# A change to a kernel

A Trainium2 kernel in raw Bass. Each change is traced through the code before it is run; then its result is given, and at the end why.

## The inputs

From the reference program:

~~~python
kernel_name = 'mk_flamingo_gated_d4_seqx_r4_3864b2'
~~~

The reference program's inputs, by name, type and shape:

~~~text
x: float32 [8, 256, 512]
ctx_2048: float32 [8, 256, 512]
g_xattn: float32 [4]
g_ffn: float32 [4]
L0_xattn_w: float32 [512]
L0_xattn_u: float32 [512]
L0_ffn_w_gate_up: float32 [2816, 512]
L0_ffn_w_down: float32 [512, 1408]
L0_ffn_norm_weight: float32 [512]
L1_xattn_Wq: float32 [512, 512]
L1_xattn_Wg: float32 [512, 512]
L1_xattn_bg: float32 [512]
L1_xattn_Wkv: float32 [1024, 512]
L1_xattn_Wo: float32 [512, 512]
L1_ffn_ln_gamma: float32 [512]
L1_ffn_ln_beta: float32 [512]
L1_ffn_spline_bases: float32 [64, 8, 16]
L1_ffn_spline_slopes: float32 [64, 8, 16]
L1_ffn_output_scale: float32 [64]
L2_xattn_time_decay: float32 [512]
L2_xattn_time_first: float32 [512]
L2_ffn_router_w: float32 [8, 512]
L2_ffn_down_w: float32 [8, 16, 512]
L2_ffn_up_w: float32 [8, 512, 16]
L3_xattn_decay: float32 []
L3_xattn_W_in: float32 [512, 512]
L3_xattn_b_in: float32 [512]
L3_xattn_W_out: float32 [512, 512]
L3_xattn_b_out: float32 [512]
L3_xattn_gamma: float32 [512]
L3_xattn_beta: float32 [512]
L3_ffn_Wq: float32 [512, 512]
L3_ffn_keys: float32 [4, 128, 2, 64]
L3_ffn_e_down: float32 [4096, 512]
L3_ffn_e_up: float32 [4096, 512]
~~~

## The kernel

This version passes the check below. Parts that the changes do not touch are left out, as marked.

~~~python
from contextlib import ExitStack
import concourse.bass as bass
from concourse import mybir
ALU = mybir.AluOpType
ACT = mybir.ActivationFunctionType
F32 = mybir.dt.float32
BF16 = mybir.dt.bfloat16
U32 = mybir.dt.uint32
AX = mybir.AxisListType
P = 128
B, T, D = 8, 256, 512
N = B * T
NT = N // P
DC = D // P
TB = T // P
# ... lines 16 to 19 left out
def here(i, h):
    return 2 * i + h + 3
def before(i, h):
    return 2 * i + h + 1
def both(i):
    return 2 * i + 4
class Phase:
# ... lines 27 to 29 left out
    def sb(self, name, shape, dt=F32):
        return self.ctx.enter_context(self.nc.sbuf_tensor(f"{self.name}_{name}", shape, dt))
    def ps(self, name, shape, dt=F32):
        return self.ctx.enter_context(self.nc.psum_tensor(f"{self.name}_{name}", shape, dt))
    def sem(self, name):
        s = self.ctx.enter_context(self.nc.semaphore(f"{self.name}_{name}"))
        self.sems.append(s)
        return s
    def pair_sem(self, name):
        s = self.sem(name)
        self.pairs.append(s)
        return s
# ... lines 42 to 52 left out
def row_stats(dve, stats, m, var, w1, w2, step, at):
    dve.tensor_tensor(w1, stats[:, :, 1], stats[:, :, 4], ALU.add).then_inc(step, 1)
    dve.tensor_tensor(w2, stats[:, :, 1], stats[:, :, 4], ALU.subtract).then_inc(step, 1)
# ... lines 56 to 62 left out
def rsqrt(dve, act_ask, act_said, asked, out, a, root, w, step, at):
    dve.wait_ge(step, at)
    dve.sem_inc(act_ask, 1)
    dve.wait_ge(act_said, asked)
    dve.reciprocal(out, root).then_inc(step, 1)
# ... lines 68 to 76 left out
def setup_phase(nc, R, A):
    ph = Phase(nc, "setup")
    g = ph.sb("g", [P, 8])
    x_in, g_in = [ph.sem(f"x_in{k}") for k in range(4)], ph.sem("g_in")
    zeroed, made, gated, stated = ph.sem("zeroed"), ph.sem("made"), ph.sem("gated"), ph.sem("stated")
    X, ident, identb, ones, tg, stats = R["X"], R["ident"], R["identb"], R["ones"], R["tg"], R["stats"]
    block = ph.start()
    QT = NT // 4
    @block.sync
    def _(sp):
        for k in range(4):
            sp.dma_start(X[:, k * QT:(k + 1) * QT, :],
                         A["x"].rearrange("(t p) c -> p t c", p=P)[:, k * QT:(k + 1) * QT, :]).then_inc(x_in[k], 16)
        sp.dma_start(g[:, 0:4], A["g_xattn"].partition_broadcast(P)).then_inc(g_in, 16)
        sp.dma_start(g[:, 4:8], A["g_ffn"].partition_broadcast(P)).then_inc(g_in, 16)
    @block.gpsimd
    def _(pool):
        pool.memset(ident[:, :], 0.0).then_inc(zeroed, 1)
        pool.memset(ones[:, :], 1.0).then_inc(made, 1)
        pool.memset(R["magic"][:, 0:1], MAGIC)
        pool.memset(R["magic"][:, 1:2], -MAGIC)
        pool.wait_ge(zeroed, 1)
        pool.affine_select(out=ident[:, :], in_=ident[:, :], compare_op=ALU.not_equal, fill=1.0, base=0,
                           pattern=[[-1, P]], channel_multiplier=1).then_inc(made, 1)
    @block.scalar
    def _(act):
        act.wait_ge(g_in, 32)
        act.activation(tg[:, :], g[:, :], ACT.Tanh).then_inc(gated, 1)
    @block.vector
    def _(dve):
        dve.wait_ge(made, 2)
        dve.tensor_copy(identb[:, :], ident[:, :]).then_inc(stated, 1)
        for k in range(4):
            dve.wait_ge(x_in[k], 16)
# ... lines 111 to 131 stand in the diff
    xn_ready, xn_used, k_ready = ph.pair_sem("xn_ready"), ph.pair_sem("xn_used"), ph.pair_sem("k_ready")
    o_ready, da_ready, de_ready, dg_ready, gc_ready = (ph.pair_sem(n) for n in ("o_ready", "da", "de", "dg", "gc"))
    a_ready, e_ready, g_ready, ev_ready = (ph.pair_sem(n) for n in ("a_ready", "e_ready", "g_ready", "ev_ready"))
# ... lines 135 to 141 stand in the diff
                     allow_slow_non_contiguous=True).then_inc(wu_in, 16)
# ... lines 143 to 184 stand in the diff
                    last = act.activation(a[h][:, c, :], a[h][:, c, :], ACT.Exp, bias=w[:, c:c + 1])
                last.then_inc(a_ready, 1)
                act.wait_ge(de_ready, here(i, h))
# ... lines 188 to 218 stand in the diff
        dve.wait_ge(step, n)
        dve.tensor_scalar(var[:, :], var[:, :], LN_EPS, None, ALU.add).then_inc(step, 1)
        n = rsqrt(dve, asked, rooted, 1, rstd[:, :], var[:, :], root[:, :], w1[:, :], step, n + 1)
        for h in range(2):
            dve.memset(o[h][:, :, 0:1], NEG).then_inc(step, 1)
            dve.memset(p[h][:, :, 0:1], 0.0).then_inc(step, 1)
            dve.memset(q[h][:, :, 0:1], 0.0).then_inc(step, 1)
        dve.wait_ge(wu_in, 32)
        if negate_exp:
            dve.wait_ge(w_ready, 1)
# ... lines 229 to 245 stand in the diff
                last.then_inc(o_ready, 1)
            for h in range(2):
                dve.wait_ge(o_ready, here(i, h))
                dve.tensor_tensor(a[h][:, :, :], o[h][:, :, 0:T], o[h][:, :, 1:T + 1], ALU.subtract).then_inc(da_ready, 1)
                dve.tensor_tensor(e[h][:, :, :], kT[h][:, :, :], o[h][:, :, 1:T + 1], ALU.subtract).then_inc(de_ready, 1)
            for h in range(2):
                dve.wait_ge(dg_ready, here(i, h))
# ... lines 253 to 290 stand in the diff
                dve.wait_ge(x_ready, here(i, h))
                for j in range(TB):
# ... lines 293 to 298 stand in the diff
    F = A["L0_ffn_w_downT"].shape[0]
    FC = F // P
    wgu, wd = ph.sb("wgu", [P, DC, 2 * F]), ph.sb("wd", [P, FC, D])
    junk = ph.sb("junk", [P, 2 * F], BF16)
    sums, tot, scale = ph.sb("sums", [P, DC + 1]), ph.sb("tot", [P, 2]), ph.sb("scale", [P, 2])
    s_ps = ph.ps("s_ps", [P, DC + 1])
    wgu_in, wd_in = [ph.sem(f"wgu_in{c}") for c in range(DC)], ph.sem("wd_in")
    summed, d_summed, added, step = ph.sem("summed"), ph.sem("d_summed"), ph.sem("added"), ph.sem("step")
    scaled, clipped, done = ph.sem("scaled"), ph.sem("clipped"), ph.sem("done")
    block = ph.start()
    parts = [(wgu[:, c, :], wgu_q[:, c, :], 0) for c in range(DC)] + [(wd[:, :, :], wd_q[:, :, :], 1)]
    @block.sync
    def _(sp):
        for c in range(DC):
            sp.dma_start(wgu[:, c, :], A["L0_ffn_w_gate_upT"][c * P:(c + 1) * P, :]).then_inc(wgu_in[c], 16)
        sp.dma_start(wd[:, :, :], A["L0_ffn_w_downT"].rearrange("(f p) n -> p f n", p=P)).then_inc(wd_in, 16)
    @block.tensor
    def _(pe):
        pe.wait_ge(summed, DC)
        pe.wait_ge(d_summed, 1)
        pe.matmul(s_ps[:, :], lhsT=R["ones"][:, :], rhs=sums[:, :], start=True, stop=True).then_inc(added, 1)
    @block.scalar
    def _(act):
        for c in range(DC):
            act.wait_ge(wgu_in[c], 16)
            if c:
                act.wait_ge(summed, c)
            act.activation(junk[:, :], wgu[:, c, :], ACT.Abs, accum_out=sums[:, c:c + 1]).then_inc(summed, 1)
        act.wait_ge(step, 5)
        for w, _, k in parts:
            act.activation(w, w, ACT.Identity, scale=scale[:, k:k + 1], bias=R["magic"][:, 0:1]).then_inc(scaled, 1)
        for n, (w, q, _) in enumerate(parts):
            act.wait_ge(clipped, n + 1)
# ... lines 332 to 338 left out
    def _(dve):
        dve.wait_ge(wd_in, 16)
        dve.tensor_reduce(sums[:, DC:DC + 1], wd[:, :, :].rearrange("p f n -> p (f n)"), AX.X, ALU.add,
                          apply_absolute_value=True).then_inc(d_summed, 1)
        dve.wait_ge(added, 1)
        dve.tensor_reduce(tot[:, 0:1], s_ps[:, 0:DC], AX.X, ALU.add).then_inc(step, 1)
        dve.tensor_copy(tot[:, 1:2], s_ps[:, DC:DC + 1]).then_inc(step, 1)
# ... lines 346 to 349 left out
        dve.reciprocal(scale[:, :], unit[:, 0:2]).then_inc(step, 1)
    ph.end()
def bitnet_phase(nc, R, A, wgu_q, wd_q, unit, gate):
    ph = Phase(nc, "L0f")
    X, identb, tg, stats, magic = R["X"], R["identb"], R["tg"], R["stats"], R["magic"]
    F = wd_q.shape[1] * P
    FC = F // P
    NP = NT // 2
    CH = [(j, min(512, F - j)) for j in range(0, F, 512)]
    NCH = len(CH)
    m, var, r1, r2, root, w1, w2 = (ph.sb(n, [P, NT]) for n in ("m", "var", "r1", "r2", "root", "w1", "w2"))
    nw = ph.sb("nw", [P, D])
    def two(n, shape, dt=F32):
        return [ph.sb(f"{n}{h}", shape, dt) for h in range(2)]
    xn, xq, xqT = two("xn", [P, D]), two("xq", [P, D], BF16), two("xqT", [P, DC, P], BF16)
    s = two("s", [P, 8])
    rl, hid = two("rl", [P, 512]), two("hid", [P, F])
    hq, hqT = two("hq", [P, F], BF16), two("hqT", [P, FC, P], BF16)
    x_ps = ph.ps("x_ps", [P, DC, P], BF16)
    g_ps, u_ps = [ph.ps(f"g_ps{k}", [P, 512]) for k in range(2)], [ph.ps(f"u_ps{k}", [P, 512]) for k in range(2)]
    h_ps = [ph.ps(f"h_ps{k}", [P, 8, P], BF16) for k in range(2)]
    o_ps = ph.ps("o_ps", [P, D])
    nw_in, step, asked, rooted = ph.sem("nw_in"), ph.sem("step"), ph.sem("asked"), ph.sem("rooted")
    xn_ready, xw_ready, am_ready, ac_ready, ar_ready, as_ready = (ph.pair_sem(n) for n in ("xn", "xw", "am", "ac", "ar", "as"))
    xm_ready, xq_ready, x_turned, xqT_ready = (ph.pair_sem(n) for n in ("xm", "xq", "x_turned", "xqT"))
    gu_ready, rl_ready, sq_ready, hid_ready = (ph.pair_sem(n) for n in ("gu", "rl", "sq", "hid"))
    hm_ready, c3_ready, hc_ready, hr_ready, hs_ready, hk_ready, hq_ready = (ph.pair_sem(n) for n in ("hm", "c3", "hc", "hr", "hs", "hk", "hq"))
    h_turned, hqT_ready, o_ready, x_ready, st_ready = (ph.pair_sem(n) for n in ("h_turned", "hqT", "o", "x", "st"))
# ... lines 378 to 382 left out
    def _(pe):
        def front(i):
            for h in range(2):
                pe.wait_ge(xq_ready, here(i, h))
                pe.wait_ge(xqT_ready, here(i, h) - 1)
                for c in range(DC):
                    last = pe.transpose(x_ps[:, c, :], xq[h][:, c * P:(c + 1) * P], identb[:, :])
                last.then_inc(x_turned, 1)
# ... lines 391 to 402 left out
        def down(i, h):
# ... lines 404 to 409 left out
            pe.wait_ge(x_ready, here(i, h) - 1)
# ... lines 411 to 413 left out
        front(0)
        up(0, 0)
        up(0, 1)
        front(1)
        with pe.Fori(0, NP - 2) as i:
# ... lines 419 to 421 left out
            front(i + 2)
# ... lines 423 to 430 left out
    def _(act):
        for n in range(2):
            act.wait_ge(asked, n + 1)
            act.activation(root[:, :], var[:, :], ACT.Sqrt).then_inc(rooted, 1)
        def used(i, h):
            return 1 if isinstance(i, int) and i == 0 else 2 * NCH * i - NCH * (1 - h) + 2
        def front(i):
            for h in range(2):
                act.wait_ge(x_turned, here(i, h))
                act.wait_ge(gu_ready, used(i, h))
                act.activation(xqT[h][:, :, :], x_ps[:, :, :], ACT.Copy).then_inc(xqT_ready, 1)
        def up(i, h):
            for j, (f0, fn) in enumerate(CH):
                k = NCH * h + j
                act.wait_ge(gu_ready, 2 * NCH * i + k + 3)
                act.activation(rl[k % 2][:, 0:fn], g_ps[k % 2][:, 0:fn], ACT.Relu).then_inc(rl_ready, 1)
                act.wait_ge(rl_ready, 2 * NCH * i + k + 3)
                act.activation(rl[k % 2][:, 0:fn], rl[k % 2][:, 0:fn], ACT.Square).then_inc(sq_ready, 1)
        def down(i, h):
            act.wait_ge(h_turned, here(i, h))
            act.wait_ge(o_ready, before(i, h))
            act.activation(hqT[h][:, 0:8, :], h_ps[0][:, :, :], ACT.Copy)
            act.activation(hqT[h][:, 8:FC, :], h_ps[1][:, 0:FC - 8, :], ACT.Copy).then_inc(hqT_ready, 1)
        front(0)
        up(0, 0)
        up(0, 1)
        front(1)
        with act.Fori(0, NP - 2) as i:
# ... lines 459 to 461 left out
            front(i + 2)
# ... lines 463 to 470 left out
    def _(pool):
        def round_hidden(i, h):
            pool.wait_ge(hk_ready, here(i, h))
            pool.wait_ge(h_turned, before(i, h))
            pool.tensor_tensor(hq[h][:, :], hid[h][:, :], magic[:, 1:2].to_broadcast([P, F]), ALU.add).then_inc(hq_ready, 1)
# ... lines 476 to 479 left out
    def _(dve):
# ... lines 481 to 485 left out
        n = rsqrt(dve, asked, rooted, 1, r1[:, :], var[:, :], root[:, :], w1[:, :], step, n + 2)
# ... lines 487 to 492 left out
        n = rsqrt(dve, asked, rooted, 2, r2[:, :], var[:, :], root[:, :], w1[:, :], step, n + 3)
        dve.wait_ge(step, n)
        dve.wait_ge(nw_in, 16)
        def front(i):
            for h in range(2):
                t = 2 * i + h
                dve.wait_ge(xm_ready, before(i, h))
                dve.tensor_scalar(xn[h][:, :], X[:, t, :], m[:, bass.ds(t, 1)], r1[:, bass.ds(t, 1)],
                                  ALU.subtract, ALU.mult).then_inc(xn_ready, 1)
            for h in range(2):
                dve.wait_ge(xn_ready, here(i, h))
                dve.tensor_tensor(xn[h][:, :], xn[h][:, :], nw[:, :], ALU.mult).then_inc(xw_ready, 1)
            for h in range(2):
                dve.wait_ge(xw_ready, here(i, h))
                dve.wait_ge(as_ready, before(i, h))
                dve.tensor_reduce(s[h][:, 0:1], xn[h][:, :], AX.X, ALU.max, apply_absolute_value=True).then_inc(am_ready, 1)
            for h in range(2):
                t = 2 * i + h
                dve.wait_ge(am_ready, here(i, h))
                dve.tensor_scalar(s[h][:, 0:1], s[h][:, 0:1], r2[:, bass.ds(t, 1)], 1e-5, ALU.mult, ALU.max).then_inc(ac_ready, 1)
            for h in range(2):
                dve.wait_ge(ac_ready, here(i, h))
                dve.reciprocal(s[h][:, 1:2], s[h][:, 0:1]).then_inc(ar_ready, 1)
            for h in range(2):
                t = 2 * i + h
                dve.wait_ge(ar_ready, here(i, h))
                dve.tensor_scalar(s[h][:, 1:2], s[h][:, 1:2], 127.0, r2[:, bass.ds(t, 1)], ALU.mult, ALU.mult).then_inc(as_ready, 1)
            for h in range(2):
                dve.wait_ge(as_ready, here(i, h))
                dve.tensor_scalar(xn[h][:, :], xn[h][:, :], s[h][:, 1:2], MAGIC, ALU.mult, ALU.add).then_inc(xm_ready, 1)
            for h in range(2):
                dve.wait_ge(xm_ready, here(i, h))
                dve.wait_ge(x_turned, before(i, h))
                dve.tensor_scalar(xq[h][:, :], xn[h][:, :], MAGIC, None, ALU.subtract).then_inc(xq_ready, 1)
# ... lines 527 to 550 left out
        def out(i, h):
            t = 2 * i + h
            dve.wait_ge(o_ready, here(i, h))
            dve.scalar_tensor_tensor(X[:, bass.ds(t, 1), :], o_ps[:, :].unsqueeze(1), s[h][:, 7:8], X[:, bass.ds(t, 1), :],
                                     ALU.mult, ALU.add).then_inc(x_ready, 1)
            dve.wait_ge(x_ready, here(i, h))
            dve.bn_stats(stats[:, t, :], X[:, t, :]).then_inc(st_ready, 1)
        dve.tensor_scalar(unit[:, 2:3], unit[:, 1:2], tg[:, gate:gate + 1], None, ALU.mult).then_inc(step, 1)
        dve.wait_ge(step, n + 1)
        front(0)
# ... lines 561 to 565 left out
        front(1)
        with dve.Fori(0, NP - 2) as i:
# ... lines 568 to 572 left out
            front(i + 2)
# ... lines 574 to 585 left out
def summary_phase(nc, R, A, KV):
    ph = Phase(nc, "L1s")
    W = ph.sb("W", [P, DC, 2 * D])
    HD = 32
    mask = ph.sb("mask", [P, P // HD, HD])
    def two(n, shape, dt=F32):
        return [ph.sb(f"{n}{h}", shape, dt) for h in range(2)]
    ct, e, k, v = two("ct", [P, DC, P]), two("e", [P, D]), two("k", [P, D]), two("v", [P, DC, 2, P])
    k_ps, v_ps = [ph.ps(f"k_ps{h}", [P, D]) for h in range(2)], [ph.ps(f"v_ps{h}", [P, D]) for h in range(2)]
    s_ps = [ph.ps(f"s_ps{g}", [P, 2, 2, P]) for g in range(2)]
    w_in, c_in = ph.sem("w_in"), [ph.sem(f"c_in{h}") for h in range(2)]
    masked, filled = ph.sem("masked"), ph.sem("filled")
    kv_ready, r_ready, e_ready, k_ready, v_ready, s_ready = (ph.pair_sem(n) for n in ("kv", "r", "e", "k", "v", "s"))
    KV_ready = ph.pair_sem("KV")
    block = ph.start()
    @block.sync
    def _(sp):
        sp.dma_start(W[:, :, :], A["L1_xattn_WkvT"].rearrange("(c p) n -> p c n", p=P)).then_inc(w_in, 16)
        ctxT = A["ctxT"].rearrange("(c p) n -> p c n", p=P)
        with sp.Fori(0, B) as i:
            for h in range(2):
                sp.wait_ge(kv_ready, before(i, h))
                sp.dma_start(ct[h][:, :, :], ctxT[:, :, bass.ds((TB * i + h) * P, P)]).then_inc(c_in[h], 16)
    @block.gpsimd
    def _(pool):
        pool.memset(mask[:, :, :], 1.0).then_inc(masked, 1)
        pool.wait_ge(masked, 1)
        pool.affine_select(out=mask[:, :, :], in_=mask[:, :, :], compare_op=ALU.is_ge, fill=0.0, base=0,
                           pattern=[[-HD, P // HD], [0, HD]], channel_multiplier=1).then_inc(masked, 1)
        pool.wait_ge(masked, 2)
        pool.affine_select(out=mask[:, :, :], in_=mask[:, :, :], compare_op=ALU.is_ge, fill=0.0, base=HD - 1,
                           pattern=[[HD, P // HD], [0, HD]], channel_multiplier=-1).then_inc(masked, 1)
        for h in range(2):
            pool.memset(v[h][:, :, 1, :], 1.0).then_inc(filled, 1)
    @block.tensor
    def _(pe):
        pe.wait_ge(w_in, 16)
        pe.wait_ge(filled, 2)
        with pe.Fori(0, B) as i:
            for h in range(2):
                pe.wait_ge(c_in[h], 16 * i + 16)
                pe.wait_ge(k_ready, before(i, h))
                pe.wait_ge(v_ready, before(i, h))
                for c in range(DC):
                    pe.matmul(k_ps[h][:, :], lhsT=ct[h][:, c, :], rhs=W[:, c, 0:D], start=(c == 0), stop=(c == DC - 1))
                for c in range(DC):
                    last = pe.matmul(v_ps[h][:, :], lhsT=ct[h][:, c, :], rhs=W[:, c, D:2 * D], start=(c == 0), stop=(c == DC - 1))
                last.then_inc(kv_ready, 1)
            for h in range(2):
                pe.wait_ge(k_ready, here(i, h))
                pe.wait_ge(v_ready, here(i, h))
            pe.wait_ge(KV_ready, before(i, 1))
            for g in range(DC):
                for h in range(2):
                    last = pe.matmul(s_ps[g // 2][:, g % 2, :, :], lhsT=k[h][:, g * P:(g + 1) * P], rhs=v[h][:, g, :, :],
                                     start=(h == 0), stop=(h == 1))
                if g % 2:
                    last.then_inc(s_ready, 1)
    @block.scalar
    def _(act):
        with act.Fori(0, B) as i:
            for h in range(2):
                act.wait_ge(kv_ready, here(i, h))
                act.wait_ge(k_ready, before(i, h))
                act.activation(e[h][:, :], k_ps[h][:, :], ACT.Relu, scale=-1.0).then_inc(r_ready, 1)
                act.wait_ge(s_ready, before(i, 1))
                act.activation(v[h][:, :, 0, :], v_ps[h][:, :].rearrange("p (g e) -> p g e", g=DC), ACT.Copy).then_inc(v_ready, 1)
                act.wait_ge(r_ready, here(i, h))
                act.activation(e[h][:, :], e[h][:, :], ACT.Exp, scale=-1.0).then_inc(e_ready, 1)
    @block.vector
    def _(dve):
        dve.wait_ge(masked, 3)
        with dve.Fori(0, B) as i:
            for h in range(2):
                dve.wait_ge(e_ready, here(i, h))
                dve.wait_ge(s_ready, before(i, 1))
                dve.scalar_tensor_tensor(k[h][:, :], k_ps[h][:, :], 0.0, e[h][:, :], ALU.max, ALU.add).then_inc(k_ready, 1)
            for g in range(2):
                dve.wait_ge(s_ready, here(i, g))
                dve.tensor_tensor(KV[:, bass.ds(4 * i + 2 * g, 2), :].rearrange("p a (b n) -> p (a b) n", b=2),
                                  s_ps[g][:, :, :, :].rearrange("p a b n -> p (a b) n"),
                                  mask[:, :, :].rearrange("p a b -> p (a b)").unsqueeze(1).to_broadcast([P, 4, P]),
                                  ALU.mult).then_inc(KV_ready, 1)
    ph.end()
def linear_attention_phase(nc, R, A, KV, gate):
    ph = Phase(nc, "L1x")
    X, ident, tg, stats = R["X"], R["ident"], R["tg"], R["stats"]
    NP = B // 2
# ... lines 674 to 676 left out
    m, var, rstd, root, w1, w2 = (ph.sb(n, [P, NT]) for n in ("m", "var", "rstd", "root", "w1", "w2"))
    def two(n, shape, dt=F32):
        return [ph.sb(f"{n}{h}", shape, dt) for h in range(2)]
    xn, xT, kv = two("xn", [P, TB, D]), two("xT", [P, DC, T]), two("kv", [P, DC, 2, P])
    e, q, sg, dn, ag = two("e", [P, DC, T]), two("q", [P, DC, T]), two("sg", [P, DC, T]), two("dn", [P, DC, T]), two("ag", [P, DC, T])
    t_ps = [ph.ps(f"t_ps{j}", [P, DC, P]) for j in range(TB)]
    q_ps, g_ps, n_ps = (ph.ps(n, [P, DC, T]) for n in ("q_ps", "g_ps", "n_ps"))
    w_in, step, asked, rooted = ph.sem("w_in"), ph.sem("step"), ph.sem("asked"), ph.sem("rooted")
    xn_ready, x_turned, xT_ready, kv_ready = (ph.pair_sem(n) for n in ("xn", "x_turned", "xT", "kv"))
    qp_ready, gp_ready, r_ready, e_ready, q_ready, sg_ready = (ph.pair_sem(n) for n in ("qp", "gp", "r", "e", "q", "sg"))
    nd_ready, dn_ready, ng_ready, rd_ready, ag_ready = (ph.pair_sem(n) for n in ("nd", "dn", "ng", "rd", "ag"))
    o_ready, x_ready, st_ready = (ph.pair_sem(n) for n in ("o", "x", "st"))
# ... lines 689 to 702 left out
    def _(pe):
        def turn(i, h):
            pe.wait_ge(xn_ready, here(i, h))
            for j in range(TB):
                for c in range(DC):
                    last = pe.transpose(t_ps[j][:, c, :], xn[h][:, j, c * P:(c + 1) * P], ident[:, :])
            last.then_inc(x_turned, 1)
        def project(i, h):
            pe.wait_ge(xT_ready, here(i, h))
            pe.wait_ge(dn_ready, here(i, h) - 1)
            for o in range(DC):
                for c in range(DC):
                    last = pe.matmul(q_ps[:, o, :], lhsT=Wq[:, c, o * P:(o + 1) * P], rhs=xT[h][:, c, :],
                                     start=(c == 0), stop=(c == DC - 1))
            last.then_inc(qp_ready, 1)
            pe.wait_ge(sg_ready, here(i, h) - 1)
            for o in range(DC):
                for c in range(DC):
                    last = pe.matmul(g_ps[:, o, :], lhsT=Wg[:, c, o * P:(o + 1) * P], rhs=xT[h][:, c, :],
                                     start=(c == 0), stop=(c == DC - 1))
            last.then_inc(gp_ready, 1)
# ... lines 724 to 793 left out
    def _(dve):
# ... lines 795 to 800 left out
        def normalise(i, h):
            dve.wait_ge(x_turned, before(i, h))
            for j in range(TB):
                t = (2 * i + h) * TB + j
                last = dve.tensor_scalar(xn[h][:, j, :], X[:, t, :], m[:, bass.ds(t, 1)], rstd[:, bass.ds(t, 1)],
                                         ALU.subtract, ALU.mult)
            last.then_inc(xn_ready, 1)
# ... lines 808 to 844 left out
def linker(eng, sem, at=0):
# ... lines 846 to 852 left out
def spline_phase(nc, R, A, gate):
    ph = Phase(nc, "L1f")
    X, ident, ones, tg, stats = R["X"], R["ident"], R["ones"], R["tg"], R["stats"]
    NTL, NCL, SL, GR = 64, 8, 8, 16
    NP = NT // 2
    BIG = 1e30
    TW = 2 * SL * GR + 3
    m, var, v0, r1, r2, root, w1, w2 = (ph.sb(n, [P, NT]) for n in ("m", "var", "v0", "r1", "r2", "root", "w1", "w2"))
    keep, shift = ph.sb("keep", [P, NT]), ph.sb("shift", [P, NT])
# ... lines 862 to 873 left out
    s_ps, mm_ps = ph.ps("s_ps", [P, D]), ph.ps("mm_ps", [NTL, 2, P])
# ... lines 875 to 877 left out
    step, chain, asked, rooted = ph.sem("step"), ph.sem("chain"), ph.sem("asked"), ph.sem("rooted")
# ... lines 879 to 884 left out
    put_ready, x_ready, st_ready = ph.pair_sem("put"), ph.pair_sem("x"), ph.pair_sem("st")
# ... lines 886 to 1064 left out
def experts_phase(nc, R, A, gate):
    ph = Phase(nc, "L2f")
    X, ident, tg, stats = R["X"], R["ident"], R["tg"], R["stats"]
    E, I = 8, 16
    EI = E * I
    NP = NT // 2
    m, var, rstd, root, w1, w2 = (ph.sb(n, [P, NT]) for n in ("m", "var", "rstd", "root", "w1", "w2"))
    W, up = ph.sb("W", [P, DC, EI + E]), ph.sb("up", [P, D])
    H, LG = ph.sb("H", [P, NT, EI]), ph.sb("LG", [P, NT, E])
    MX, WT, FI, K1, MK, RM = ph.sb("MX", [P, NT]), ph.sb("WT", [P, NT, E]), ph.sb("FI", [P, E]), ph.sb("K1", [P, NT, E]), ph.sb("MK", [P, NT, E]), ph.sb("RM", [P, NT, E])
    def two(n, shape):
        return [ph.sb(f"{n}{h}", shape) for h in range(2)]
    xn, xT, a, aT = two("xn", [P, D]), two("xT", [P, DC, P]), two("a", [P, EI]), two("aT", [P, P])
    t_ps = [ph.ps(f"t_ps{h}", [P, DC, P]) for h in range(2)]
# ... lines 1079 to 1081 left out
    w_in, step, chain, asked, rooted, iota_made = (ph.sem(n) for n in ("w_in", "step", "chain", "asked", "rooted", "iota"))
    xn_ready, turned, xT_ready, h_ready, H_ready, LG_ready = (ph.pair_sem(n) for n in ("xn", "turned", "xT", "h", "H", "LG"))
    ex_asked, ex_ready = ph.sem("ex_asked"), ph.sem("ex")
    a_ready, a_turned, aT_ready, o_ready, x_ready, st_ready = (ph.pair_sem(n) for n in ("a", "a_turned", "aT", "o", "x", "st"))
# ... lines 1086 to 1193 left out
def decay_phase(nc, R, A, gate, x_dram):
    ph = Phase(nc, "L3x")
    X, ident, ones, tg, stats = R["X"], R["ident"], R["ones"], R["tg"], R["stats"]
    NP = NT // 2
    m, var, rstd, root, w1, w2 = (ph.sb(n, [P, NT]) for n in ("m", "var", "rstd", "root", "w1", "w2"))
# ... lines 1199 to 1207 left out
    s_ps, t_ps, m_ps, p_ps = ph.ps("s_ps", [B, D]), ph.ps("t_ps", [P, DC, B]), ph.ps("m_ps", [P, DC, B]), ph.ps("p_ps", [B, D])
    b_ps = [ph.ps(f"b_ps{h}", [P, D]) for h in range(2)]
    c_in, w_in, v_in, d_in = [ph.sem(f"c_in{k}") for k in range(2)], ph.sem("w_in"), ph.sem("v_in"), ph.sem("d_in")
    step, chain, asked, rooted, kept, sel_made, wsel_made = (ph.sem(n) for n in ("step", "chain", "asked", "rooted", "kept", "sel", "wsel"))
    summed, copied, turned, turned_back, mixed, mixed_back, proj, proj_back = (ph.sem(n) for n in ("summed", "copied", "turned", "turned_back", "mixed", "mixed_back", "proj", "proj_back"))
    spread, SB_ready = ph.pair_sem("spread"), ph.pair_sem("SB")
    y_ready, y_stat, z_ready, zg_ready, xb_ready, x_ready = (ph.pair_sem(n) for n in ("y", "y_stat", "z", "zg", "xb", "x"))
# ... lines 1215 to 1235 left out
    def _(pool):
        pool.memset(sel[:, :, :], 0.0).then_inc(sel_made, 1)
        pool.wait_ge(sel_made, 1)
        pool.affine_select(out=sel[:, :, :], in_=sel[:, :, :], compare_op=ALU.not_equal, fill=1.0, base=0,
                           pattern=[[-1, B], [0, P]], channel_multiplier=1).then_inc(sel_made, 1)
# ... lines 1241 to 1347 left out
def route_phase(nc, R, A, name, x_dram, xT, TR):
    ph = Phase(nc, name)
    ident, ones = R["ident"], R["ones"]
    NP = NT // 2
    HD, NK, KB = 4, 128, 8
# ... lines 1353 to 1355 left out
    m, var, rstd, root, w1, w2 = (ph.sb(n, [P, NT]) for n in ("m", "var", "rstd", "root", "w1", "w2"))
    Wq, Kd = ph.sb("Wq", [P, DC, D]), ph.sb("Kd", [P, HD, 2 * NK])
    def two(n, shape, dt=F32):
        return [ph.sb(f"{n}{h}", shape, dt) for h in range(2)]
    xn, qT, sims = two("xn", [P, D]), two("qT", [P, HD, P]), two("sims", [P, 2 * HD, NK])
    best, at = two("best", [P, 2 * HD, KB]), two("at", [P, 2 * HD, KB], U32)
    sums, fin, pk = two("sums", [P, HD, KB, KB]), two("fin", [P, HD, KB]), two("pk", [P, HD, KB], U32)
    I, FW, PK = ph.sb("I", [P, 2, NT, S]), ph.sb("FW", [P, NT, S]), ph.sb("PK", [P, NT, S])
    PH = ph.sb("PH", [P, NT, S])
    kio, sec, M = ph.sb("kio", [P, KB]), ph.sb("sec", [P, 1]), ph.sb("M", [P, NT * S, KB])
    t_ps = [ph.ps(f"t_ps{h}", [P, DC, P]) for h in range(2)]
    q_ps = [ph.ps(f"q_ps{h}", [P, HD, P]) for h in range(2)]
    s_ps = [ph.ps(f"s_ps{h}", [P, 2 * HD, NK]) for h in range(2)]
    x_in, w_in, k_in, zeroed, io_made = [ph.sem(f"x_in{k}") for k in range(4)], ph.sem("w_in"), ph.sem("k_in"), ph.sem("zeroed"), ph.sem("io")
    step, chain, asked, rooted = ph.sem("step"), ph.sem("chain"), ph.sem("asked"), ph.sem("rooted")
    xn_ready, turned, xT_ready, q_ready, qT_ready, s_ready, sims_ready = (ph.pair_sem(n) for n in ("xn", "turned", "xT", "q", "qT", "s", "sims"))
# ... lines 1372 to 1434 left out
    def _(dve):
# ... lines 1436 to 1446 left out
        def normalise(t, h):
            dve.tensor_scalar(xn[h][:, :], X8[:, t, :], m[:, bass.ds(t, 1)], rstd[:, bass.ds(t, 1)],
                              ALU.subtract, ALU.mult).then_inc(xn_ready, 1)
# ... lines 1450 to 1514 left out
def retrieve_phase(nc, R, A, name, x_dram, xT, TR, gate, out):
    ph = Phase(nc, name)
# ... lines 1517 to 1519 left out
    NP = EB // 2
    GR = CH // 4 // EB
    def two(n, shape, dt=F32):
        return [ph.sb(f"{n}{h}", shape, dt) for h in range(2)]
    G = ph.sb("G", [P, 2, EB, CH])
# ... lines 1525 to 1533 left out
    oh_ready, g_ready, G_ready = (ph.pair_sem(n) for n in ("oh", "g", "G"))
    xr_in, summed, y_ready, stored = ph.sem("xr_in"), ph.sem("summed"), ph.sem("y"), ph.sem("stored")
# ... lines 1536 to 1559 left out
    def weigh(pe, i, h):
        pe.wait_ge(oh_ready, here(i, h))
        pe.wait_ge(G_ready, before(i, h))
        for g in range(GR):
            last = pe.matmul(g_ps[h][:, g, :], lhsT=oh2[h][:, g, :], rhs=oh1[h][:, g, :], start=True, stop=True)
        last.then_inc(g_ready, 1)
# ... lines 1566 to 1595 left out
    def keep(act, i, q, k, h):
        act.wait_ge(g_ready, here(i, h))
        act.activation(G[:, q % 2, :, :].rearrange("p e (a l) -> p a e l", a=4)[:, :, :, bass.ds((2 * k + h) * GR, GR)],
                       g_ps[h][:, :, :].rearrange("p g (a e) -> p a e g", a=4), ACT.Copy).then_inc(G_ready, 1)
# ... lines 1600 to 1646 left out
    ph = Phase(nc, "store")
# ... lines 1648 to 1655 left out
def build(nc, A, out):
    with ExitStack() as ctx:
        def sb(name, shape, dt=F32):
            return ctx.enter_context(nc.sbuf_tensor(name, shape, dt))
        R = {"ident": sb("ident", [P, P]), "identb": sb("identb", [P, P], BF16),
# ... lines 1661 to 1663 left out
        with nc.sbuf_tensor("X", [P, NT, D], F32) as X:
# ... lines 1665 to 1668 left out
            if FIRST <= 2 <= LAST:
                F = A["L0_ffn_w_downT"].shape[0]
                with nc.sbuf_tensor("wgu_q", [P, DC, 2 * F], BF16) as wgu_q, nc.sbuf_tensor("wd_q", [P, F // P, D], BF16) as wd_q, \
                        nc.sbuf_tensor("unit", [P, 3], F32) as unit:
                    ternary_phase(nc, R, A, wgu_q, wd_q, unit)
                    bitnet_phase(nc, R, A, wgu_q, wd_q, unit, 4)
            if FIRST <= 3 <= LAST:
                with nc.sbuf_tensor("KV", [P, B * DC, 2 * P], F32) as KV:
# ... lines 1677 to 1688 left out
        if LAST == 8:
            if FIRST == 8:
                x7 = A["x"]
            with nc.sbuf_tensor("xT", [P, DC, 4, NT * 32], F32) as xT, nc.sbuf_tensor("TR", [P, 3, NT * 32], F32) as TR:
# ... lines 1693 to 1726 left out
    arrays, A = {}, {}
# ... lines 1728 to 1730 left out
        A[name] = nc.dram_tensor(f"in_{name}", a.shape, mybir.dt.from_np(a.dtype), kind="ExternalInput").ap()
# ... lines 1732 to 1735 left out
~~~

## The check

Each version is built for the chip and then run in the instruction-level simulator with its race detector on. The run must end, and the outputs must be finite and agree with the reference within bounds. A version can fail by a data race, a semaphore race, a deadlock, NaN or inf, wrong values, a read of memory that it has not written, or a refusal by the build. The simulator fills memory that was never written with NaN and refuses most reads of bytes that still belong to an earlier tile.

## Change 1, to the kernel above

~~~diff
--- before.py
+++ after.py
@@ -111,21 +111,22 @@
             with dve.Fori(k * QT, (k + 1) * QT) as t:
                 dve.bn_stats(stats[:, t, :], X[:, t, :]).then_inc(stated, 1)
     ph.end()
-def wkv_phase(nc, R, A, name, gate, w_name, u_name, negate_exp):
+def wkv_phase(nc, R, A, name, gate, w_name, u_name, negate_exp, KV=None):
     ph = Phase(nc, name)
     X, ident, tg, stats = R["X"], R["ident"], R["tg"], R["stats"]
     NP = B // 2
+    HD = 32
     m, var, rstd, root, w1, w2 = (ph.sb(n, [P, NT]) for n in ("m", "var", "rstd", "root", "w1", "w2"))
     w, u = ph.sb("w", [P, DC]), ph.sb("u", [P, DC])
     def two(n, shape):
         return [ph.sb(f"{n}{h}", shape) for h in range(2)]
-    xn = two("xn", [P, TB, D])
-    kT, vT = two("kT", [P, DC, T]), two("vT", [P, DC, T])
+    xn = ph.sb("xn", [P, TB, D])
+    V = ph.sb("V", [P, 4, DC, T])
+    kT = two("kT", [P, DC, T])
     o, p, q = (two(n, [P, DC, T + 1]) for n in "opq")
     a, e, g = two("a", [P, DC, T]), two("e", [P, DC, T]), two("g", [P, DC, T])
-    ev, num, r, tt = two("ev", [P, DC, T]), two("num", [P, DC, T]), two("r", [P, DC, T]), two("tt", [P, DC, T])
-    k_ps = [ph.ps(f"k_ps{j}", [P, DC, P]) for j in range(4)]
-    y_ps = [ph.ps(f"y_ps{j}", [P, DC, P]) for j in range(4)]
+    den, num, r = two("den", [P, DC, T]), two("num", [P, DC, T]), two("r", [P, DC, T])
+    t_ps = [ph.ps(f"t_ps{j}", [P, DC, P]) for j in range(TB)]
     wu_in, v_in = ph.sem("wu_in"), [ph.pair_sem(f"v_in{h}") for h in range(2)]
     step, asked, rooted, w_ready = ph.sem("step"), ph.sem("asked"), ph.sem("rooted"), ph.sem("w_ready")
     inited = ph.sem("inited")
@@ -135,7 +136,18 @@
     pq_ready, qv_ready, num_ready, den_ready = (ph.pair_sem(n) for n in ("pq", "qv", "num", "den"))
     ln_ready, r_ready, t_ready, r2_ready, yd_ready = (ph.pair_sem(n) for n in ("ln", "r", "t", "r2", "yd"))
     y_ready, yT_ready, x_ready, st_ready = (ph.pair_sem(n) for n in ("y", "yT", "x", "st"))
+    if KV is not None:
+        W, mask = ph.sb("W", [P, DC, 2 * D]), ph.sb("mask", [P, P // HD, HD])
+        ct, se, sk, sv = two("ct", [P, DC, P]), two("se", [P, D]), two("sk", [P, D]), two("sv", [P, DC, 2, P])
+        k_ps, v_ps = [ph.ps(f"k_ps{h}", [P, D]) for h in range(2)], [ph.ps(f"v_ps{h}", [P, D]) for h in range(2)]
+        s_ps = [ph.ps(f"s_ps{g}", [P, 2, 2, P]) for g in range(2)]
+        W_in, c_in = ph.sem("W_in"), [ph.sem(f"c_in{h}") for h in range(2)]
+        masked, filled = ph.sem("masked"), ph.sem("filled")
+        kv_ready, sr_ready, se_ready, sk_ready, sv_ready, s_ready = (ph.pair_sem(n) for n in ("kv", "sr", "se", "sk", "sv", "s"))
+        KV_ready = ph.pair_sem("KV")
     block = ph.start()
+    def slot(i, h):
+        return (i % 2) * 2 + h
     @block.sync
     def _(sp):
         sp.dma_start(w[:, :], A[w_name].rearrange("(c p) -> p c", p=P),
@@ -143,42 +155,97 @@
         sp.dma_start(u[:, :], A[u_name].rearrange("(c p) -> p c", p=P),
                      allow_slow_non_contiguous=True).then_inc(wu_in, 16)
         ctxT = A["ctxT"].rearrange("(c p) n -> p c n", p=P)
-        with sp.Fori(0, NP) as i:
+        def load_v(i, h):
+            sp.dma_start(V[:, slot(i, h), :, :], ctxT[:, :, bass.ds((2 * i + h) * T, T)]).then_inc(v_in[h], 16)
+        def load_ct(b, j):
+            sp.wait_ge(kv_ready, before(b, j))
+            sp.dma_start(ct[j][:, :, :], ctxT[:, :, bass.ds((TB * b + j) * P, P)]).then_inc(c_in[j], 16)
+        for h in range(2):
+            load_v(0, h)
+        if KV is not None:
+            sp.dma_start(W[:, :, :], A["L1_xattn_WkvT"].rearrange("(c p) n -> p c n", p=P)).then_inc(W_in, 16)
+        with sp.Fori(0, NP - 1) as i:
             for h in range(2):
                 sp.wait_ge(y_ready, before(i, h))
-                sp.dma_start(vT[h][:, :, :], ctxT[:, :, bass.ds((2 * i + h) * T, T)]).then_inc(v_in[h], 16)
+                load_v(i + 1, h)
+            if KV is not None:
+                for b in (2 * i, 2 * i + 1):
+                    for j in range(TB):
+                        load_ct(b, j)
+        if KV is not None:
+            for b in (B - 2, B - 1):
+                for j in range(TB):
+                    load_ct(b, j)
     @block.tensor
     def _(pe):
-        with pe.Fori(0, NP) as i:
+        def turn(i):
             for h in range(2):
                 pe.wait_ge(xn_ready, here(i, h))
-                pe.wait_ge(k_ready, before(i, h))
+                pe.wait_ge(k_ready, here(i, h) - 1)
+                pe.wait_ge(x_ready, before(i, 1))
                 for j in range(TB):
                     for c in range(DC):
-                        last = pe.transpose(k_ps[2 * h + j][:, c, :], xn[h][:, j, c * P:(c + 1) * P], ident[:, :])
+                        last = pe.transpose(t_ps[j][:, c, :], xn[:, j, c * P:(c + 1) * P], ident[:, :])
                 last.then_inc(xn_used, 1)
+        def turn_back(i, fronts):
             for h in range(2):
                 pe.wait_ge(y_ready, here(i, h))
-                pe.wait_ge(x_ready, before(i, h))
+                pe.wait_ge(k_ready, both(fronts))
+                pe.wait_ge(x_ready, here(i, h) - 1)
                 for j in range(TB):
                     for c in range(DC):
-                        last = pe.transpose(y_ps[2 * h + j][:, c, :], tt[h][:, c, j * P:(j + 1) * P], ident[:, :])
+                        last = pe.transpose(t_ps[j][:, c, :], num[h][:, c, j * P:(j + 1) * P], ident[:, :])
                 last.then_inc(yT_ready, 1)
+        def project(b, j):
+            if KV is None:
+                return
+            pe.wait_ge(c_in[j], 16 * b + 16)
+            pe.wait_ge(sk_ready, before(b, j))
+            pe.wait_ge(sv_ready, before(b, j))
+            for c in range(DC):
+                pe.matmul(k_ps[j][:, :], lhsT=ct[j][:, c, :], rhs=W[:, c, 0:D], start=(c == 0), stop=(c == DC - 1))
+            for c in range(DC):
+                last = pe.matmul(v_ps[j][:, :], lhsT=ct[j][:, c, :], rhs=W[:, c, D:2 * D], start=(c == 0), stop=(c == DC - 1))
+            last.then_inc(kv_ready, 1)
+        def add_up(b):
+            if KV is None:
+                return
+            for j in range(2):
+                pe.wait_ge(sk_ready, here(b, j))
+                pe.wait_ge(sv_ready, here(b, j))
+            pe.wait_ge(KV_ready, before(b, 1))
+            for g_ in range(DC):
+                for j in range(2):
+                    last = pe.matmul(s_ps[g_ // 2][:, g_ % 2, :, :], lhsT=sk[j][:, g_ * P:(g_ + 1) * P], rhs=sv[j][:, g_, :, :],
+                                     start=(j == 0), stop=(j == 1))
+                if g_ % 2:
+                    last.then_inc(s_ready, 1)
+        def finish(i, fronts):
+            project(2 * i, 0)
+            project(2 * i, 1)
+            project(2 * i + 1, 0)
+            add_up(2 * i)
+            turn_back(i, fronts)
+            project(2 * i + 1, 1)
+            add_up(2 * i + 1)
+        if KV is not None:
+            pe.wait_ge(W_in, 16)
+            pe.wait_ge(filled, 2)
+        turn(0)
+        with pe.Fori(0, NP - 1) as i:
+            turn(i + 1)
+            finish(i, i + 1)
+        finish(NP - 1, NP - 1)
     @block.scalar
     def _(act):
-        act.wait_ge(wu_in, 32)
-        if negate_exp:
-            act.activation(w[:, :], w[:, :], ACT.Exp).then_inc(w_ready, 1)
-        act.wait_ge(asked, 1)
-        act.activation(root[:, :], var[:, :], ACT.Sqrt).then_inc(rooted, 1)
-        act.wait_ge(inited, 1)
-        with act.Fori(0, NP) as i:
+        def take(i):
             for h in range(2):
                 act.wait_ge(xn_used, here(i, h))
-                act.wait_ge(g_ready, before(i, h))
+                act.wait_ge(pq_ready, before(i, h))
                 for j in range(TB):
-                    last = act.activation(kT[h][:, :, j * P:(j + 1) * P], k_ps[2 * h + j][:, :, :], ACT.Copy)
+                    last = act.activation(kT[h][:, :, j * P:(j + 1) * P], t_ps[j][:, :, :], ACT.Copy)
                 last.then_inc(k_ready, 1)
+        def weigh(i):
             for h in range(2):
                 act.wait_ge(da_ready, here(i, h))
                 for c in range(DC):
@@ -188,31 +255,85 @@
                 act.activation(e[h][:, :, :], e[h][:, :, :], ACT.Exp).then_inc(e_ready, 1)
                 act.wait_ge(gc_ready, here(i, h))
                 act.activation(g[h][:, :, :], g[h][:, :, :], ACT.Exp).then_inc(g_ready, 1)
+        def invert(i):
             for h in range(2):
                 act.wait_ge(den_ready, here(i, h))
                 act.wait_ge(yd_ready, before(i, h))
-                act.activation(r[h][:, :, :], g[h][:, :, :], ACT.Ln).then_inc(ln_ready, 1)
+                act.activation(r[h][:, :, :], den[h][:, :, :], ACT.Ln).then_inc(ln_ready, 1)
+            for h in range(2):
                 act.wait_ge(ln_ready, here(i, h))
                 act.activation(r[h][:, :, :], r[h][:, :, :], ACT.Exp, scale=-1.0).then_inc(r_ready, 1)
+        def context(b, j):
+            if KV is None:
+                return
+            act.wait_ge(kv_ready, here(b, j))
+            act.wait_ge(sk_ready, before(b, j))
+            act.activation(se[j][:, :], k_ps[j][:, :], ACT.Relu, scale=-1.0).then_inc(sr_ready, 1)
+            act.wait_ge(s_ready, before(b, 1))
+            act.activation(sv[j][:, :, 0, :], v_ps[j][:, :].rearrange("p (g e) -> p g e", g=DC), ACT.Copy).then_inc(sv_ready, 1)
+            act.wait_ge(sr_ready, here(b, j))
+            act.activation(se[j][:, :], se[j][:, :], ACT.Exp, scale=-1.0).then_inc(se_ready, 1)
+        act.wait_ge(wu_in, 32)
+        if negate_exp:
+            act.activation(w[:, :], w[:, :], ACT.Exp).then_inc(w_ready, 1)
+        act.wait_ge(asked, 1)
+        act.activation(root[:, :], var[:, :], ACT.Sqrt).then_inc(rooted, 1)
+        act.wait_ge(inited, 1)
+        take(0)
+        weigh(0)
+        with act.Fori(0, NP - 1) as i:
+            take(i + 1)
+            context(2 * i, 0)
+            invert(i)
+            context(2 * i, 1)
+            weigh(i + 1)
+            context(2 * i + 1, 0)
+            context(2 * i + 1, 1)
+        context(B - 2, 0)
+        invert(NP - 1)
+        context(B - 2, 1)
+        context(B - 1, 0)
+        context(B - 1, 1)
     @block.gpsimd
     def _(pool):
-        with pool.Fori(0, NP) as i:
+        if KV is not None:
+            pool.memset(mask[:, :, :], 1.0).then_inc(masked, 1)
+            pool.wait_ge(masked, 1)
+            pool.affine_select(out=mask[:, :, :], in_=mask[:, :, :], compare_op=ALU.is_ge, fill=0.0, base=0,
+                               pattern=[[-HD, P // HD], [0, HD]], channel_multiplier=1).then_inc(masked, 1)
+            pool.wait_ge(masked, 2)
+            pool.affine_select(out=mask[:, :, :], in_=mask[:, :, :], compare_op=ALU.is_ge, fill=0.0, base=HD - 1,
+                               pattern=[[HD, P // HD], [0, HD]], channel_multiplier=-1).then_inc(masked, 1)
+            for h in range(2):
+                pool.memset(sv[h][:, :, 1, :], 1.0).then_inc(filled, 1)
+        def bonus(i):
             for h in range(2):
                 pool.wait_ge(o_ready, here(i, h))
                 pool.wait_ge(k_ready, here(i, h))
-                pool.wait_ge(t_ready, before(i, h))
                 pool.tensor_tensor(g[h][:, :, :], kT[h][:, :, :], o[h][:, :, 0:T], ALU.subtract).then_inc(dg_ready, 1)
+        def add_v(i):
             for h in range(2):
                 pool.wait_ge(v_in[h], 16 * i + 18)
                 pool.wait_ge(e_ready, here(i, h))
-                pool.wait_ge(pq_ready, before(i, h))
-                pool.tensor_tensor(ev[h][:, :, :], e[h][:, :, :], vT[h][:, :, :], ALU.mult).then_inc(ev_ready, 1)
-            for h in range(2):
-                pool.wait_ge(pq_ready, here(i, h))
-                pool.wait_ge(yd_ready, before(i, h))
-                pool.tensor_tensor(num[h][:, :, :], q[h][:, :, 0:T], vT[h][:, :, :], ALU.mult).then_inc(qv_ready, 1)
-                pool.wait_ge(qv_ready, here(i, h))
-                pool.tensor_tensor(num[h][:, :, :], p[h][:, :, 0:T], num[h][:, :, :], ALU.subtract).then_inc(num_ready, 1)
+                pool.wait_ge(gc_ready, here(i, h))
+                pool.tensor_tensor(kT[h][:, :, :].unsqueeze(1), e[h][:, :, :].unsqueeze(1), V[:, bass.ds(slot(i, h), 1), :, :],
+                                   ALU.mult).then_inc(ev_ready, 1)
+        def numerator(i, h):
+            pool.wait_ge(pq_ready, here(i, h))
+            pool.wait_ge(yT_ready, before(i, h))
+            pool.tensor_tensor(num[h][:, :, :].unsqueeze(1), q[h][:, :, 0:T].unsqueeze(1), V[:, bass.ds(slot(i, h), 1), :, :],
+                               ALU.mult).then_inc(qv_ready, 1)
+            pool.wait_ge(qv_ready, here(i, h))
+            pool.tensor_tensor(num[h][:, :, :], p[h][:, :, 0:T], num[h][:, :, :], ALU.subtract).then_inc(num_ready, 1)
+        bonus(0)
+        add_v(0)
+        with pool.Fori(0, NP - 1) as i:
+            numerator(i, 0)
+            bonus(i + 1)
+            numerator(i, 1)
+            add_v(i + 1)
+        numerator(NP - 1, 0)
+        numerator(NP - 1, 1)
     @block.vector
     def _(dve):
         n = row_stats(dve, stats, m[:, :], var[:, :], w1[:, :], w2[:, :], step, 0)
@@ -229,17 +350,17 @@
             dve.tensor_scalar(w[:, :], w[:, :], -1.0, None, ALU.mult).then_inc(step, 1)
         dve.wait_ge(step, n + 6 + int(negate_exp))
         dve.sem_inc(inited, 1)
-        with dve.Fori(0, NP) as i:
-            for h in range(2):
-                dve.wait_ge(xn_used, before(i, h))
+        def normalise(i):
+            for h in range(2):
+                dve.wait_ge(xn_used, here(i, h) - 1)
                 for j in range(TB):
                     t = (2 * i + h) * TB + j
-                    last = dve.tensor_scalar(xn[h][:, j, :], X[:, t, :], m[:, bass.ds(t, 1)], rstd[:, bass.ds(t, 1)],
+                    last = dve.tensor_scalar(xn[:, j, :], X[:, t, :], m[:, bass.ds(t, 1)], rstd[:, bass.ds(t, 1)],
                                              ALU.subtract, ALU.mult)
                 last.then_inc(xn_ready, 1)
+        def front(i):
             for h in range(2):
                 dve.wait_ge(k_ready, here(i, h))
-                dve.wait_ge(dg_ready, before(i, h))
                 for c in range(DC):
                     last = dve.tensor_tensor_scan(o[h][:, c, 1:T + 1], w[:, c:c + 1].to_broadcast([P, T]),
                                                   kT[h][:, c, :], NEG, ALU.add, ALU.max)
@@ -253,38 +374,42 @@
                 for c in range(DC):
                     last = dve.tensor_scalar(g[h][:, c, :], g[h][:, c, :], u[:, c:c + 1], EXP_MAX, ALU.add, ALU.min)
                 last.then_inc(gc_ready, 1)
+        def sums(i):
             for h in range(2):
                 dve.wait_ge(a_ready, here(i, h))
                 dve.wait_ge(ev_ready, here(i, h))
                 dve.wait_ge(num_ready, before(i, h))
                 for c in range(DC):
-                    dve.tensor_tensor_scan(p[h][:, c, 1:T + 1], a[h][:, c, :], ev[h][:, c, :], 0.0, ALU.mult, ALU.add)
+                    dve.tensor_tensor_scan(p[h][:, c, 1:T + 1], a[h][:, c, :], kT[h][:, c, :], 0.0, ALU.mult, ALU.add)
                     last = dve.tensor_tensor_scan(q[h][:, c, 1:T + 1], a[h][:, c, :], e[h][:, c, :], 0.0, ALU.mult, ALU.add)
                 last.then_inc(pq_ready, 1)
             for h in range(2):
                 dve.wait_ge(pq_ready, here(i, h))
                 dve.wait_ge(g_ready, here(i, h))
-                dve.tensor_tensor(g[h][:, :, :], q[h][:, :, 0:T], g[h][:, :, :], ALU.add).then_inc(den_ready, 1)
+                dve.tensor_tensor(den[h][:, :, :], q[h][:, :, 0:T], g[h][:, :, :], ALU.add).then_inc(den_ready, 1)
+        def invert(i):
             for h in range(2):
                 dve.wait_ge(r_ready, here(i, h))
-                dve.wait_ge(yT_ready, before(i, h))
-                dve.tensor_tensor(tt[h][:, :, :], g[h][:, :, :], r[h][:, :, :], ALU.mult).then_inc(t_ready, 1)
+                dve.tensor_tensor(den[h][:, :, :], den[h][:, :, :], r[h][:, :, :], ALU.mult).then_inc(t_ready, 1)
             for h in range(2):
                 dve.wait_ge(t_ready, here(i, h))
-                dve.scalar_tensor_tensor(r[h][:, :, :], tt[h][:, :, :], -2.0, r[h][:, :, :], ALU.add, ALU.mult).then_inc(r2_ready, 1)
+                dve.scalar_tensor_tensor(r[h][:, :, :], den[h][:, :, :], -2.0, r[h][:, :, :], ALU.add, ALU.mult).then_inc(r2_ready, 1)
+        def result(i):
             for h in range(2):
                 dve.wait_ge(r2_ready, here(i, h))
                 dve.wait_ge(num_ready, here(i, h))
-                dve.tensor_tensor(tt[h][:, :, :], num[h][:, :, :], r[h][:, :, :], ALU.mult).then_inc(yd_ready, 1)
+                dve.tensor_tensor(num[h][:, :, :], num[h][:, :, :], r[h][:, :, :], ALU.mult).then_inc(yd_ready, 1)
             for h in range(2):
                 dve.wait_ge(yd_ready, here(i, h))
                 dve.wait_ge(v_in[h], 16 * i + 18)
-                dve.tensor_tensor(tt[h][:, :, :], vT[h][:, :, :], tt[h][:, :, :], ALU.subtract).then_inc(y_ready, 1)
+                dve.tensor_tensor(num[h][:, :, :].unsqueeze(1), V[:, bass.ds(slot(i, h), 1), :, :],
+                                  num[h][:, :, :].unsqueeze(1), ALU.subtract).then_inc(y_ready, 1)
+        def add_to_x(i):
             for h in range(2):
                 dve.wait_ge(yT_ready, here(i, h))
                 for j in range(TB):
                     t = (2 * i + h) * TB + j
-                    last = dve.scalar_tensor_tensor(X[:, t, :], y_ps[2 * h + j][:, :, :].rearrange("p c n -> p (c n)"),
+                    last = dve.scalar_tensor_tensor(X[:, t, :], t_ps[j][:, :, :].rearrange("p c n -> p (c n)"),
                                                     tg[:, gate:gate + 1], X[:, t, :], ALU.mult, ALU.add)
                 last.then_inc(x_ready, 1)
             for h in range(2):
@@ -293,6 +418,48 @@
                     t = (2 * i + h) * TB + j
                     last = dve.bn_stats(stats[:, t, :], X[:, t, :])
                 last.then_inc(st_ready, 1)
+        def context(b, j):
+            if KV is None:
+                return
+            dve.wait_ge(se_ready, here(b, j))
+            dve.wait_ge(s_ready, before(b, 1))
+            dve.scalar_tensor_tensor(sk[j][:, :], k_ps[j][:, :], 0.0, se[j][:, :], ALU.max, ALU.add).then_inc(sk_ready, 1)
+        def keep(b):
+            if KV is None:
+                return
+            for g_ in range(2):
+                dve.wait_ge(s_ready, here(b, g_))
+                dve.tensor_tensor(KV[:, bass.ds(4 * b + 2 * g_, 2), :].rearrange("p a (b n) -> p (a b) n", b=2),
+                                  s_ps[g_][:, :, :, :].rearrange("p a b n -> p (a b) n"),
+                                  mask[:, :, :].rearrange("p a b -> p (a b)").unsqueeze(1).to_broadcast([P, 4, P]),
+                                  ALU.mult).then_inc(KV_ready, 1)
+        if KV is not None:
+            dve.wait_ge(masked, 3)
+        normalise(0)
+        front(0)
+        with dve.Fori(0, NP - 1) as i:
+            normalise(i + 1)
+            sums(i)
+            context(2 * i, 0)
+            front(i + 1)
+            context(2 * i, 1)
+            invert(i)
+            context(2 * i + 1, 0)
+            result(i)
+            keep(2 * i)
+            add_to_x(i)
+            context(2 * i + 1, 1)
+            keep(2 * i + 1)
+        sums(NP - 1)
+        context(B - 2, 0)
+        context(B - 2, 1)
+        invert(NP - 1)
+        context(B - 1, 0)
+        result(NP - 1)
+        keep(B - 2)
+        add_to_x(NP - 1)
+        context(B - 1, 1)
+        keep(B - 1)
     ph.end()
 def ternary_phase(nc, R, A, wgu_q, wd_q, unit):
     ph = Phase(nc, "ternary")
~~~

### Trace

1. The hunks in order.
   - `wkv_phase` gains `KV=None`. `xn` becomes one buffer. `vT` becomes `V` [P,4,DC,T]. `ev` and `tt` go and `den` comes. `k_ps`/`y_ps` (8 banks) become `t_ps` (2 banks).
   - Under `KV is not None` there are new `W`, `mask`, `ct`, `se`, `sk`, `sv`, `k_ps`, `v_ps`, `s_ps` and semaphores. `slot(i, h)` is new.
   - SP: V loads run one trip ahead, in slot `(i % 2) * 2 + h`. There are optional `ct` loads.
   - PE: split into `turn`, `turn_back`, `project`, `add_up`, `finish`. `turn(0)` comes before a loop of NP-1 trips.
   - ACT: `take`, `weigh`, `invert`, `context`, pipelined.
   - Pool: `bonus`, `add_v` (writes into `kT`), `numerator`.
   - DVE: `normalise`, `front`, `sums`, `invert`, `result` (in `num`), `add_to_x`, `context`, `keep`, and a new order of calls.

2. Which branches run? The diff leaves `build` alone, and `KV` defaults to None. The `wkv_phase` call is in left-out lines, but unchanged lines cannot name a parameter that did not exist before. So KV is None, and `project`, `add_up`, `context` and `keep` return at once.

3. Space. [P,4,256] F32 is 4 KiB per partition. The old large buffers were xn 8, kT and vT 16, o/p/q about 24, a/e/g 24, and ev/num/r/tt 32, near 104 KiB. The new ones are xn 4, V 16, kT 8, o/p/q 24, a/e/g 24, and den/num/r 24, near 100 KiB. PSUM takes 2 banks. Even with KV it would be 2+2+2+2 = 8 banks. Space shrinks.

4. Start value of a pair semaphore. `before(0, 1)` is 2 and must pass at the start in the working summary phase (`act.wait_ge(s_ready, before(i, 1))` stands ahead of any `s_ready` increment). `here(0, 0)` is 3 and must need one increment. `v_in` is a pair semaphore waited for at `16 * i + 18`, which is 2 + 16. So the start is 2, with one increment per (i, h).

5. V loads. SP issues `load_v(0, h)`. Then in trip 0 it waits for `y_ready` >= `before(0, h)`, which is 1 or 2 and open at once, and issues `load_v(1, h)` on the same `v_in[h]`. Can both be in flight at Pool's wait for 18? Yes: nothing separates them. The Trainium skill's DMA page says that two DMAs in flight sharing one semaphore can fill each other's count, so `v_in[h]` >= 18 need not mean that load 0 has landed. In the old loop, load i waited for y(i-1,h), which itself followed the `v_in` wait, so one was in flight at a time. This is a real weakness; whether it is reported depends on how the completions are treated. It stays open as a semaphore race.

6. Slot reuse. Load 2 goes to slots 0 and 1 after y(0,h). The last reader of that slot is `result(0)`, whose completion is that increment, and it waited for `num_ready` and, through `sums`, for `ev_ready`. The overwrite is ordered.

7. Prologue, h=0. DVE `normalise(0)` waits for `xn_used` >= 2, writes `xn`, and `xn_ready` becomes 3. PE `turn(0)` waits for `xn_ready` 3, `k_ready` >= 2 and `x_ready` >= `before(0, 1)` = 2. All are met, and `xn_used` becomes 3. ACT `take(0)` waits for `xn_used` 3 and `pq_ready` 1, copies `t_ps` to `kT[0]`, and `k_ready` becomes 3.
   For h=1, DVE waits for `xn_used` 3 and PE for `k_ready` 3. At the end `xn_used` = `k_ready` = `xn_ready` = 4. The single `xn` and the shared `t_ps` are handed over correctly here.

8. Prologue, rest. DVE `front(0)` gives o, da and de. Pool `bonus(0)` gives dg. DVE gives gc, and ACT `weigh(0)` gives a, e and g. Pool `add_v(0)` waits for v_in, e and gc and then overwrites `kT`. The readers of `kT` are the scan, the `e` subtraction and Pool's own `bonus`. All are behind `gc_ready` or `e_ready`, so that alias holds.

9. Loop trip 0 on PE starts with `turn(i + 1)` = `turn(1)`, at h=0. Its waits are:
   - `xn_ready` >= `here(1, 0)` = 5;
   - `k_ready` >= 4, already met;
   - `x_ready` >= `before(1, 1)` = 2*1+1+1 = 4.
   `x_ready` stands at 2. Who raises it to 4?

10. The only increments of `x_ready` are in DVE `add_to_x(i)`, two per call. The first two come from `add_to_x(0)`. It begins with `dve.wait_ge(yT_ready, here(i, h))`, 3 for h=0. `yT_ready` is raised only in PE `turn_back(0, 1)`, inside `finish(0, 1)`. The PE loop body is `turn(i + 1)` and then `finish(i, i + 1)`, so that increment stands behind the blocked wait on the same engine. A wait holds its own stream, and no other engine runs PE's transposes. The cycle is closed: `turn(1)` -> `x_ready` 4 -> `add_to_x(0)` -> `yT_ready` 3 -> `turn_back(0)` -> after `turn(1)`.

11. Does the cycle rest on a misread start value? It would open only if `x_ready` started at 4 or more. Then `here` waits on the same kind of semaphore would pass with nothing produced, against step 4. The reuse of `t_ps` by `turn(1)` needs only the readers from trip -1, a value of 2. The line asks for one whole trip more.

12. State of the other engines. DVE in trip 0: `normalise(1)` h=0 waits for `xn_used` 4, met, and raises `xn_ready` to 5. For h=1 it waits for `here(1, 1) - 1` = 5, which needs `turn(1)` h=0. DVE stops there, before even `sums(0)`. ACT `take(1)` waits for `xn_used` 5. Pool `numerator(0, 0)` waits for `pq_ready` 3, which `sums(0)` never gives. SP gets `y_ready` >= 3 in trip 1 from nobody. All five stop.

13. Remaining places, briefly. `turn_back` waits for `k_ready` both(fronts) = 6 in trip 0, after `turn(1)`, which is consistent with ACT. `numerator` waits for `yT_ready` before writing `num` again, and `num` is read last by the transposes. ACT writes `r` after `yd_ready` of the trip before. `den` of trip i+1 is written by DVE after `invert(i)` on DVE, whose `t_ready`/`r2_ready` were waited for; ACT's Ln read is behind `r_ready`. The operands of `tensor_tensor` on Pool are all SBUF, so Pool does not touch PSUM. The `%` on a loop register in `slot` depends on the builder, which the Trainium skill does not describe.

14. Weighing. Two faults stand. The shared `v_in[h]` makes a semaphore race possible early in the phase, depending on how the detector treats two DMAs issued by one queue. The `x_ready` wait in `turn(i + 1)` blocks PE in the first trip on every schedule, and DVE, ACT, Pool and SP stop behind it. The certain one ranks first. The forecast is a deadlock in the first trip of the first `wkv_phase`, with a semaphore race as the main alternative.

Verdict before the run: it deadlocks (chance of passing: 3 in 100).

### Result

The version failed with a semaphore race.

~~~text
SemaphoreRace: Pool (I-571) waits for semaphore $110 L0x_v_in0 >= 18, which can be met by SP (I-288) (incremented it to 18) and also by SP (I-318) (incremented it to 34): on hardware the wait may pass after either.
~~~

## Trying a fix

Step 5 found this race: I-288 is load 0, I-318 load 1, and I-571 the wait in `add_v(0)`. SP must see load i landed before issuing load i+1; one wait in the loop supplies that for Pool and DVE. The deadlock of steps 9 and 10 is mended too.

~~~diff
--- before.py
+++ after.py
@@ -168,4 +168,5 @@
             for h in range(2):
                 sp.wait_ge(y_ready, before(i, h))
+                sp.wait_ge(v_in[h], 16 * i + 18)
                 load_v(i + 1, h)
             if KV is not None:
@@ -183,5 +184,4 @@
                 pe.wait_ge(xn_ready, here(i, h))
                 pe.wait_ge(k_ready, here(i, h) - 1)
-                pe.wait_ge(x_ready, before(i, 1))
                 for j in range(TB):
                     for c in range(DC):
@@ -234,4 +234,5 @@
         turn(0)
         with pe.Fori(0, NP - 1) as i:
+            pe.wait_ge(x_ready, before(i, 1))
             turn(i + 1)
             finish(i, i + 1)
~~~

Load i brings `v_in[h]` to 16 * i + 18 before load i+1 is issued, so its increment follows those that every wait counts. The load still runs one trip ahead. PE now asks for `x_ready` 2 * i + 2, given by `add_to_x(i - 1)`, the last reader of `t_ps`; `turn(0)` has no earlier reader. No space is added. The main risk is another ordering fault in the reused `kT`, `g` or `num` that the race hid. Chance of passing: 84 in 100.

The patched version passed the check.

The run confirms that the race is gone and the program now ends; the patched version was not run on a chip. The `v_in[h]` wait cures the race. It gives up overlap between successive loads of one half, and the wait for h=0 also holds the next load for h=1. No run tested the `x_ready` hunk alone, so its need rests on the code. At i = 0 its value 2 is the start value, not the work of `add_to_x(i - 1)`. The printed code shows no other place to mend.

## Why change 1 failed

The Trainium skill's page "DMA: Bandwidth & Descriptors" gives the deciding rule: up to 16 engines add their shares separately, so another load's shares can fill a count before the first load has landed. The page reports stale partitions from this pattern on trn2, so a chip could read stale `V`. A later increment is safe once it is ordered after those that the wait counts; the old loop had that order through `y_ready`. For the hang, a wait must not need work that stands behind it on its own engine.

The trace in hindsight. Step 5 had the right pair and page, but left the race "open", depending on "how the completions are treated". The printed code had already settled it: `before(0, h)` is at most 2, so nothing separates the loads.

Step 14 then called the race only "possible" and ranked the hang first. Step 8 already placed `add_v(0)` ahead of Pool's loop. Its inputs come from V load 0, `turn(0)`, `take(0)`, `front(0)` and `weigh(0)`, and none of them needs `turn(1)`. So Pool meets the raced wait even though PE later blocks.

The hang of steps 9 to 12 is real by the code, though the failing run did not report it. The patched version does not have it: the wait now stands in PE's loop before `turn(i + 1)`. `turn(1)` asks for 2, and `turn(2)` asks for 4, which `add_to_x(0)` supplies.

To carry over. When a load is moved one trip ahead, check that the next load on the same semaphore is issued after the previous load's full count, or after the waits that count it. The issuing queue may wait for that count itself, or another semaphore may carry the order, as `y_ready` did in the old loop. Where a hang is found as well, check whether the raced wait can be reached without the work that stands behind the blocked one.
